# A change to a kernel

A Trainium2 kernel in raw Bass. Each change is traced through the code before it is run; then its result is given, and at the end why.

## The inputs

From the reference program:

~~~python
kernel_name = 'mk_macaron_d2_jaxref_r8_ed6a13'
~~~

The reference program's inputs, by name, type and shape:

~~~text
L0_attn_x: float32 [4, 256, 256]
L0_attn_Wq: float32 [2048, 256]
L0_attn_Wk: float32 [512, 256]
L0_attn_Wv: float32 [512, 256]
L0_attn_Wo: float32 [256, 2048]
L0_ffn_w_gate_up: float32 [2048, 256]
L0_ffn_w_down: float32 [256, 1024]
L1_attn_W_qkv: float32 [768, 256]
L1_attn_W_o: float32 [256, 256]
L1_ffn_gate_w: float32 [8, 256]
L1_ffn_w_gate: float32 [8, 256, 176]
L1_ffn_w_up: float32 [8, 256, 176]
L1_ffn_w_down: float32 [8, 176, 256]
L1_ffn_sw_gate: float32 [256, 704]
L1_ffn_sw_up: float32 [256, 704]
L1_ffn_sw_down: float32 [704, 256]
L1_ffn_shared_gate_w: float32 [256, 1]
~~~

## The kernel

This version passes the check below. Parts that the changes do not touch are left out, as marked.

~~~python
import math
from contextlib import ExitStack
import concourse.bass as bass
from concourse import mybir
P = 128
D = 256
KD = D // P
NB = 4
S = 256
TOK = NB * S
TT = TOK // P
HALF = TOK // 2
TPH = HALF // P
UPH = 2
# ... lines 15 to 36 left out
SC1 = DH1 ** -0.5
VC1 = DH1 + 1
NG1 = H1
BLK1 = 3
EPS = 1e-5
SX = 2.0 ** 6
SW = 2.0 ** 10
SH = 2.0 ** 5
SQ = 2.0 ** 4
SP = 2.0 ** 10
A_N, B_N, C_N, D_N = GLU + D, 4 * D, GLU, D
F32, F16, BF16, I32 = mybir.dt.float32, mybir.dt.float16, mybir.dt.bfloat16, mybir.dt.int32
# ... lines 49 to 59 left out
def macaron(nc, x_in, wa_in, wb_in, wc_in, wd_in, wg_in, rope0_in, rope1_in, mask_in, idf_in,
# ... lines 61 to 63 left out
    with ctx:
        def sb(name, shape, dt):
            return ctx.enter_context(nc.sbuf_tensor(name, shape, dt))
        def sem(name):
            return ctx.enter_context(nc.semaphore(name))
# ... lines 69 to 73 left out
        WA16 = WA[:, 0:A_N * JF].bitcast(F16).rearrange("p (c s n) -> p c s n", c=JF, s=2)
        WB16 = WB[:, 0:B_N * JF].bitcast(F16).rearrange("p (h s n) -> p h s n", h=H0, s=2)
        WC16 = WC[:, 0:C_N * JS].bitcast(F16).rearrange("p (c s n) -> p c s n", c=JS, s=2)
        WE16 = WE[:, 0:G_N * E].bitcast(F16).rearrange("p (e k s n) -> p e k s n", e=E, k=2, s=2)
        WN = WB[:, D_N * 9:D_N * 9 + N_N * (E + 1)]
        WN16 = WN[0:KH, 0:N_N * E].bitcast(F16).rearrange("p (e k s n) -> p e k s n", e=E, k=2, s=2)
        WD16 = WB[:, 0:D_N * 8].bitcast(F16).rearrange("p (c s n) -> p c s n", c=8, s=2)
        WGR = sb("WGR", [P, KD, 16], F32)
        WGS = sb("WGS", [P, 2, KD, 16], F16)
        X = sb("X", [P, TT, D], F32)
        XT = sb("XT", [P, 2, KD, TOK], F16)
# ... lines 85 to 92 left out
        NK0 = 2 * KV0 * HALF
        KVR = sb("KVR", [P, NK0 + 2 * TT * KV0 * P], F16)
        KT0 = KVR[:, 0:NK0].rearrange("p (s g t) -> p s g t", s=2, g=KV0)
# ... lines 96 to 102 stand in the diff
        QT0 = ARENA[:, 2560:3584].bitcast(F16).rearrange("p (a s n) -> p a s n", a=2, s=2)
# ... lines 104 to 110 stand in the diff
        RE = ROUT[:, 576:832].rearrange("p (a t n) -> p a t n", a=4, t=TPH)
        EQ = ROUT[:, 832:896].rearrange("p (k t e) -> p k t e", k=2, t=TPH)
        EX = ROUT[:, 896:960].rearrange("p (k t e) -> p k t e", k=2, t=TPH)
# ... lines 114 to 123 left out
        MSK = sb("MSK", [P, TT, E], F16)
# ... lines 125 to 136 left out
        MB1 = sb("MB1", [P, 2, 4], BF16)
        R1 = sb("R1", [P, 2, 4], F32)
        VB1 = WA[:, 0:TT * H1 * VC1].bitcast(F16).rearrange("p (s t h n) -> p s t h n", s=2, t=TT, h=H1)
# ... lines 140 to 142 left out
        XTB = WA[:, 5900:6412].bitcast(F16).rearrange("p (a s k t) -> p a s k t", a=2, s=2, k=KD)
        HTB = WA[0:KH, 6412:6924].bitcast(F16).rearrange("p (a s k t) -> p a s k t", a=2, s=2, k=2)
# ... lines 145 to 147 left out
        ROPE0 = sb("ROPE0", [P, 2, S], F32)
        ROPE1 = sb("ROPE1", [P, 2, 2, DH1], F32)
        MASK = sb("MASK", [P, P], BF16)
        IDH = sb("IDH", [P, P], F16)
        IDB = sb("IDB", [P, P], BF16)
        IDF = sb("IDF", [P, P], F32)
        ZERO = sb("ZERO", [P, P], F16)
        SWT = sb("SWT", [P, 1], F32)
        LNSP = sb("LNSP", [P, 1], F32)
        LNSP2 = sb("LNSP2", [P, 1], F32)
        TRI = sb("TRI", [P, E, E], F32)
        ONES = sb("ONES", [P, 512], F16)
        LOW = sb("LOW", [P, P], F16)
        PS = ctx.enter_context(nc.psum_tensor("PS", [P, 8, 512], F32))
# ... lines 162 to 198 left out
        pv_done, ot_hi, ot_lo, proj_done = sem("pv_done"), sem("ot_hi"), sem("ot_lo"), sem("proj_done")
        kz_zero, ones_set = sem("kz_zero"), sem("ones_set")
        qk1_in, v1_in, v1_hi, v1_lo = sem("qk1_in"), sem("v1_in"), sem("v1_hi"), sem("v1_lo")
# ... lines 202 to 208 stand in the diff
            if not isinstance(count, int) or count > 0:
                eng.wait_ge(semaphore, count)
        TILES = [JF, JF, JS, JS]
        STEPS = [0, 2 * JF, 4 * JF, 4 * JF + 2 * JS, 4 * JF + 4 * JS]
        GLU_TURN, GLU_OF = [0, 2, 3, 6], [0, 2, 3, 5]
        Y_SCALE = [0.5 / (SH * SW), 1.0 / (SQ * SW), 0.5 / (SH * SW), 0.5 / (SH * SW), 1.0 / (SQ * SW),
# ... lines 215 to 224 left out
        def y_ready(eng, phase, u):
# ... lines 226 to 229 left out
            elif phase == 1:
# ... lines 231 to 298 left out
        def run_glu(eng, f, hf, step, side, parts=(0, 99)):
# ... lines 300 to 309 left out
            with eng.Fori(1, pairs) as pair:
# ... lines 311 to 318 left out
        def lagged(i, x, k, n):
            if isinstance(i, int) and not 0 <= 4 * i + x - k < 4 * n:
                return None
            return (i - 1 if x < k else i), (x - k) % 4
        P0, P1 = H0 // 2, H1 // 4
        N_CONST = 3
        def half_of(q, hf):
            return slice(hf * HALF, (hf + 1) * HALF)
        def odd_bank(hf):
            return 2 * (1 - hf)
# ... lines 329 to 336 stand in the diff
            return 2 * hf + i if i < 2 else 4 + i
        @block.sync
        def _(sp):
# ... lines 340 to 358 left out
            for table in XS:
                t3 = table.rearrange("(a p) d -> p a d", p=P)
                sp.dma_start(t3[:, :, 0:D + 1], ROUT[:, 0:D + 1].rearrange("p (o n) -> p o n", o=1)
                             .broadcast_to([P, ROWS // P, D + 1])).then_inc(dma_z, 16)
# ... lines 363 to 370 left out
            def expert_blocks(m):
# ... lines 372 to 374 left out
                for b in range(NBK):
                    g = NBK * m + b
                    row = sp.value_load(TBL[0:1, 1, b:b + 1], min_val=0, max_val=ROWS // P - 1)
                    after(sp, xb_turned, g - 2)
                    after(sp, dix_done, g - 2)
# ... lines 380 to 392 left out
        def _(pool):
            pl = nc.gpsimd
            pl.memset(ZERO[:, :], 0.0).then_inc(zeroed, 1)
            pl.memset(ONES[:, :], 1.0).then_inc(zeroed, 1)
            pl.memset(NHALF[:, :], -0.5).then_inc(zeroed, 1)
            pl.memset(LNSP[:, :], math.log(SP)).then_inc(zeroed, 1)
            pl.memset(SWT[:, :], SW).then_inc(zeroed, 1)
            pool.wait_ge(zeroed, 5)
            def turn(n, hf, units=range(UPH)):
                for u in (UPH * hf + i for i in units):
                    c = norm_count(n, u)
                    pool.wait_ge(bn_done, 2 * c + 2)
                    pl.tensor_scalar(RSTD[:, u, 0, :], MV[:, u, :, 1], SX ** -2, EPS * SX ** -2,
                                     ALU.mult, ALU.add).then_inc(var_scaled, 1)
                    pool.wait_ge(var_scaled, c + 1)
                    pl.tensor_tensor(RSTD[:, u, 1, :], RSTD[:, u, 0, :], NHALF[:, :],
                                     ALU.pow).then_inc(rstd_done, 1)
            def split(c, raw, hi, lo, back):
# ... lines 411 to 415 left out
                pl.tensor_tensor(r, r, by.broadcast_to(list(r.shape)), ALU.mult).then_inc(w_scaled, 1)
                pool.wait_ge(w_scaled, c + 1)
                pl.tensor_tensor(share(lo, 1), r, share(hi, 1), ALU.subtract).then_inc(w_lo_pool, 1)
            def glu_step(f, hf, j, a):
# ... lines 420 to 422 left out
                if low_on_pool(f, hf, j):
                    pool.wait_ge(hid_hi, st + 1)
                    r = rows(f, j)
                    pl.tensor_tensor(HH[r, a, 1, :], T3[r, :], HH[r, a, 0, :], ALU.subtract).then_inc(hid_lo, 1)
# ... lines 427 to 432 left out
            def scatter(n, hf, tiles=range(TPH)):
                m = ROUTED.index((n, hf)) // 2
                pool.wait_ge(dma_z, 64)
                pool.wait_ge(idx_done, ROUTED.index((n, hf)) + 1)
                for t in (TPH * hf + i for i in tiles):
                    for k in range(2):
                        pl.indirect_dma_start(XS[m], bass.IndirectOffsetOnAxis(ap=IDX[:, k, t:t + 1], axis=0),
                                              XN[:, t // 2, t % 2, :], None,
                                              bounds_check=ROWS - 1).then_inc(scattered[hf], 16)
            def results(m, b):
# ... lines 443 to 445 left out
                pl.indirect_dma_start(YT, bass.IndirectOffsetOnAxis(ap=DIX[:, b:b + 1], axis=0), YB[:, g % 3, :], None,
                                      bounds_check=2 * ROWS + 2 * TOK - 1).then_inc(yb_out[g % 3], 16)
            def prepare1(i):
# ... lines 449 to 451 left out
                k6 = KZ1.rearrange("p (h e) t -> p h e t", e=2)
                rows = slice(P // 2, P) if i % 2 == 0 else slice(0, P // 2)
                heads = slice(i // 2 * H1 // 4, (i // 2 + 1) * H1 // 4)
                pl.memset(k6[rows, heads, i % 2, :], 0.0).then_inc(kz_zero, 1)
                pool.wait_ge(kz_zero, i + 1)
                if i == 3:
                    pool.wait_ge(down_done, STEPS[2])
                    pl.memset(VB1[:, 0, :, :, DH1:], 1.0).then_inc(ones_set, 1)
                    pool.wait_ge(ones_set, 1)
                    pl.memset(VB1[:, 1, :, :, DH1:], 0.0).then_inc(ones_set, 1)
                    pool.wait_ge(ones_set, 2)
            def rope_sine(r, a):
                pool.wait_ge(rope_swap, 2 * r + 2)
                t2 = T2[:, a, :].rearrange("p (b t) -> p b t", b=2)
                pl.tensor_tensor(t2, t2, ROPE0[:, 1:2, :].broadcast_to([P, 2, S]), ALU.mult).then_inc(rope_sin, 1)
            def rope_add(r, a):
                pool.wait_ge(rope_cos, r + 1)
                pool.wait_ge(rope_sin, r + 1)
                pl.tensor_tensor(T1[:, a, :], T1[:, a, :], T2[:, a, :], ALU.add).then_inc(rope_sum, 1)
            def step0(hf, p, x):
                st, r = NS0 * hf + 4 * p + x, RU * hf + KV0 + 2 * p
                more, before = not (isinstance(p, int) and p == P0 - 1), not (isinstance(p, int) and p == 0)
                if x == 0 and before:
                    rope_add(r + 1, 1)
                if x == 2 and more:
# ... lines 477 to 480 left out
                pl.tensor_tensor(pr, pr, rs.broadcast_to([P, 2, S]), ALU.mult).then_inc(norm_done, 1)
                if x % 2 and more:
                    rope_sine(r + 2 + x // 2, x // 2)
            def attention0(hf, n, th):
                for i in range(KV0 + 2):
                    rope_sine(RU * hf + i, i % 2)
                    rope_add(RU * hf + i, i % 2)
                    if i == (4 if hf else 2):
                        turn(n, th)
                for x in range(4):
                    step0(hf, 0, x)
                with pool.Fori(1, P0 - 1) as p:
# ... lines 493 to 496 left out
            def rotated1(t, a):
                pool.wait_ge(rope1_mul, 3 * t + 3)
                pl.tensor_tensor(T1[:, a, :], T1[:, a, :], T2[:, a, :], ALU.add).then_inc(rope1_sum, 1)
            def qk1_low(t, a):
                pool.wait_ge(qk1_hi, 2 * t + 2)
                t4 = T1[:, a, :].rearrange("p (h o n) -> p h o n", o=1, n=DH1)
                q4 = QK1[:, a, 0:H1, :].rearrange("p h (c s n) -> p h c s n", c=2, s=2)
                k4 = QK1[:, a, H1:, :].rearrange("p h (s c n) -> p h s c n", c=2, s=2)
                pl.tensor_tensor(q4[:, :, :, 1, :], t4[:, 0:H1].broadcast_to([P, H1, 2, DH1]),
# ... lines 506 to 511 stand in the diff
            pl.memset(ROUT[:, 0:D + 1], 0.0).then_inc(rows_zero, 1)
            pl.iota(IOT[:, :], [[1, 32]], base=0, channel_multiplier=0).then_inc(iota_done, 1)
            pl.iota(IDP[:, :], [[2 * P, ROWS // P + TT]], base=0, channel_multiplier=2).then_inc(iota_done, 1)
# ... lines 515 to 522 left out
            scatter(3, 1)
# ... lines 524 to 528 left out
                if i % 6 == 5:
                    prepare1(i // 6)
            turn(4, 0)
# ... lines 532 to 544 stand in the diff
                results(1, b)
        @block.scalar
        def _(act):
            sc = nc.scalar
            act.dma_start(IDF[:, :], idf_in).then_inc(dma_id, 16)
            act.dma_start(WGR[:, :, :], wg_in).then_inc(dma_wg, 16)
            act.dma_start(T3[:, 0:P], mask_in).then_inc(dma_mask, 16)
            def split(c, raw, hi, lo, back):
                after(act, w_lo, c - back + 1)
                after(act, w_lo_pool, c - back + 1)
                sc.activation(hi, raw, ACT.Copy, scale=SW).then_inc(w_hi, 1)
            def turn_high(n, hf):
                for u in range(UPH * hf, UPH * hf + UPH):
                    act.wait_ge(turned, turn_count(n, u) + 1)
                    sc.activation(XT[:, 0, :, u * S:(u + 1) * S],
                                  PS[:, turn_bank(n, u), :].rearrange("p (k t) -> p k t", k=KD),
                                  ACT.Copy).then_inc(turned_hi, 1)
            def routing(n, hf):
                m = ROUTED.index((n, hf))
                act.wait_ge(route_diff, m + 1)
                sc.activation(RE[:, 1, :, 0:E], RE[:, 0, :, 0:E], ACT.Exp).then_inc(route_act, 1)
                sc.activation(RE[:, 1, :, E:GATES], RL[:, :, E:GATES], ACT.Tanh, scale=0.5).then_inc(route_act, 1)
            def glu_step(f, hf, j, a):
# ... lines 568 to 575 left out
                after(act, gated, st)
# ... lines 577 to 579 left out
                sc.activation(T1[r, 0, :], PS[r, GATE[a], :], ACT.Tanh, scale=0.5 / (SX * SW)).then_inc(tanh_done, 1)
                if last_tile(f, j):
                    sc.activation(T1[r, 1, :], PS[P // 2:, GATE[a], :], ACT.Copy).then_inc(up_done, 1)
# ... lines 583 to 585 left out
                after(act, down_done, st if isinstance(j, int) and j == 0 else st - 1)
                sc.activation(HH[r, a, 0, :], T3[r, :], ACT.Copy).then_inc(hid_hi, 1)
# ... lines 588 to 593 left out
            def rope_swapped(r, bank, a):
                act.wait_ge(rope_in, r + 1)
                after(act, rope_sum, r - 1)
                lo, hi = slice(0, P // 2), slice(P // 2, P)
                sc.activation(T2[lo, a, :], PS[hi, bank, :], ACT.Copy).then_inc(rope_swap, 1)
                sc.activation(T2[hi, a, :], PS[lo, bank, :], ACT.Copy).then_inc(rope_swap, 1)
            def rope_high(r, a, hi):
                act.wait_ge(rope_sum, r + 1)
                sc.activation(hi, T1[:, a, :], ACT.Copy).then_inc(rope_hi, 1)
            def step0(hf, p, x):
                st, r = NS0 * hf + 4 * p + x, RU * hf + KV0 + 2 * p
                more, before = not (isinstance(p, int) and p >= P0 - 1), not (isinstance(p, int) and p in (0, P0))
                if lagged(p, x, 2, P0):
                    act.wait_ge(pt_done, st - 1)
                    after(act, pv_done, st - 3)
                    bank = odd_bank(hf) + 1 if x % 2 else 6
                    sc.activation(PT0[:, x % 2, 0, :], PS[:, bank, :], ACT.Copy, scale=SP).then_inc(pt_hi, 1)
                if lagged(p, x, 0, P0):
                    act.wait_ge(shift_done, st + 1)
                    bank = odd_bank(hf) if x % 2 else 5
                    for qt in range(2):
                        sc.activation(PR0[:, x % 2, qt * S:(qt + 1) * S], PS[:, bank, qt * S:(qt + 1) * S],
                                      ACT.Exp, bias=ST[:, x % 2, 1, qt:qt + 1], scale=SC0 / SQ ** 2,
                                      accum_out=ST[:, x % 2, 2, qt:qt + 1]).then_inc(exp_done, 1)
                if lagged(p, x, 3, P0):
                    act.wait_ge(pv_done, st - 2)
                    sc.activation(OT0[:, 1 - x % 2, 0, :], PS[:, OB, 0:S], ACT.Copy, scale=1 / SP).then_inc(ot_hi, 1)
# ... lines 621 to 628 left out
            def attention0(hf, n, th):
                r = RU * hf
                def value_high(i):
                    t = TPH * hf + i
                    act.wait_ge(v_in, t + 1)
                    sc.activation(V0[:, 0, t, :], PS[:, value_bank(hf, i), :], ACT.Copy,
                                  scale=SQ / (SX * SW)).then_inc(v_hi, 1)
# ... lines 636 to 657 left out
                with act.Fori(1, P0 - 1) as p:
# ... lines 659 to 662 left out
            def values1_high(hf, i, t):
                act.wait_ge(v1_in, t + 1)
                sc.activation(VB1[:, 0, t, :, 0:DH1], PS[:, v_bank(hf, i), 0:D].rearrange("p (h n) -> p h n", n=DH1),
                              ACT.Copy, scale=SQ / (SX * SW)).then_inc(v1_hi, 1)
            def qk1_high(hf, t, a):
# ... lines 668 to 673 left out
                sc.activation(q4[:, :, :, 0, :], t4[:, 0:H1].broadcast_to([P, H1, 2, DH1]),
                              ACT.Copy).then_inc(qk1_hi, 1)
                sc.activation(k4[:, :, 0, :, :], t4[:, H1:].broadcast_to([P, H1, 2, DH1]),
                              ACT.Copy).then_inc(qk1_hi, 1)
            def copies1(hf, i, t):
                act.wait_ge(qk1_turned, t + 1)
                q = PS[:, TURN1B, :].bitcast(F16).rearrange("p (h t) -> p h t", t=P)
                k = PS[P // 2:, TURN1B + 1, :].bitcast(F16).rearrange("p (h t) -> p h t", t=P)
                sc.activation(QT1[:, :, ds(i * P, P)], q, ACT.Copy).then_inc(q1_copied, 1)
                act.wait_ge(k1_copied, t + 1)
                sc.activation(KZ1.rearrange("p (h e) t -> p h e t", e=2)[P // 2:, :, 1, ds(i * P, P)], k,
                              ACT.Copy).then_inc(q1_copied, 1)
            def expert_blocks(m):
                def tokens_high(b):
                    g = NBK * m + b
                    act.wait_ge(xb_turned, g + 1)
                    after(act, gu_done, g - 1)
                    sc.activation(XTB[:, g % 2, 0], PS[:, TXB, 0:2 * P].rearrange("p (k t) -> p k t", k=KD),
                                  ACT.Copy).then_inc(xtb_hi, 1)
                def gate_tanh(b):
                    g = NBK * m + b
                    act.wait_ge(gu_done, g + 1)
                    after(act, gu_gated, g - 1)
                    sc.activation(T1[:, g % 2, 0:I_EXP], PS[:, GUB[g % 2], 0:I_EXP], ACT.Tanh,
                                  scale=0.5 / (SX * SW)).then_inc(gu_tanh, 1)
                def result(b):
                    g = NBK * m + b
                    act.wait_ge(ye_done, g + 1)
                    after(act, yb_out[g % 3], 16 * slot_uses(g))
                    sc.activation(YB[:, g % 3, :], PS[:, YBK[g % 2], 0:D], ACT.Copy,
                                  scale=0.5 / (SH * SW)).then_inc(ye_copied, 1)
                def hidden_high(b):
                    g = NBK * m + b
                    act.wait_ge(he_turned, g + 1)
                    after(act, ye_done, g - 1)
                    sc.activation(HTB[:, g % 2, 0], PS[0:KH, THB, 0:2 * P].rearrange("p (k t) -> p k t", k=2),
                                  ACT.Copy).then_inc(htb_hi, 1)
                tokens_high(0)
                tokens_high(1)
                for i in range(NBK + 2):
# ... lines 714 to 719 left out
                    if i + 2 < NBK:
                        tokens_high(i + 2)
                    if m == 0 and 2 <= i < 18 and i % 2 == 0:
# ... lines 723 to 750 stand in the diff
                    qk1_high(1, TPH + i, i % 2)
                act.wait_ge(kz_zero, 4)
                for i in range(TPH):
# ... lines 754 to 772 left out
            sc.activation(LNSP2[:, :], LNSP[:, :], ACT.Tanh).then_inc(table, 1)
# ... lines 774 to 777 left out
            sc.activation(WGS[:, 0, :, :], WGR[:, :, :], ACT.Copy, scale=SW).then_inc(wg_hi, 1)
# ... lines 779 to 802 left out
        def _(dve):
            v = nc.vector
            def split(c, raw, hi, lo, back):
                dve.wait_ge(w_hi, c + 1)
                v.scalar_tensor_tensor(share(lo, 0), share(raw, 0), SW, share(hi, 0), ALU.mult,
                                       ALU.subtract).then_inc(w_lo, 1)
# ... lines 809 to 855 left out
            def turn_norm(n, hf, units=range(UPH)):
                if n == 4:
                    dve.wait_ge(scattered[hf], 16 * 2 * TPH)
                for u in (UPH * hf + i for i in units):
                    dve.wait_ge(rstd_done, norm_count(n, u) + 1)
                    for t in range(2):
                        v.tensor_scalar(XN[:, u, t, 0:D], X[:, 2 * u + t, :], MV[:, u, t, 0:1],
                                        RSTD[:, u, 1, t:t + 1], ALU.subtract, ALU.mult).then_inc(xn_done, 1)
            def turn_low(n, hf):
                for u in range(UPH * hf, UPH * hf + UPH):
                    dve.wait_ge(turned_hi, turn_count(n, u) + 1)
                    v.tensor_tensor(XT[:, 1, :, u * S:(u + 1) * S],
                                    PS[:, turn_bank(n, u), :].rearrange("p (k t) -> p k t", k=KD),
                                    XT[:, 0, :, u * S:(u + 1) * S], ALU.subtract).then_inc(turned_lo, 1)
# ... lines 870 to 876 left out
            def routing_ranks(n, hf):
# ... lines 878 to 886 left out
                v.tensor_tensor(RE[:, 0, :, 0:E], l, per_expert(m), ALU.subtract).then_inc(route_diff, 1)
# ... lines 888 to 947 left out
            def glu_step(f, hf, j, a):
# ... lines 949 to 959 left out
                scale = 0.5 * SH / (SX * SW) ** 2
# ... lines 961 to 968 left out
                if not low_on_pool(f, hf, j):
                    dve.wait_ge(hid_hi, st + 1)
                    v.tensor_tensor(HH[r, a, 1, :], T3[r, :], HH[r, a, 0, :], ALU.subtract).then_inc(hid_lo, 1)
# ... lines 972 to 998 left out
            def expert_blocks(m):
                def tokens_low(b):
                    g = NBK * m + b
                    dve.wait_ge(xtb_hi, g + 1)
                    v.tensor_tensor(XTB[:, g % 2, 1], PS[:, TXB, 0:2 * P].rearrange("p (k t) -> p k t", k=KD),
                                    XTB[:, g % 2, 0], ALU.subtract).then_inc(xtb_lo, 1)
# ... lines 1005 to 1014 left out
                def hidden_low(b):
                    g = NBK * m + b
                    dve.wait_ge(htb_hi, g + 1)
                    v.tensor_tensor(HTB[:, g % 2, 1], PS[0:KH, THB, 0:2 * P].rearrange("p (k t) -> p k t", k=2),
                                    HTB[:, g % 2, 0], ALU.subtract).then_inc(htb_lo, 1)
# ... lines 1020 to 1037 left out
            def rope_cosine(r, bank, a):
                dve.wait_ge(rope_swap, 2 * r + 2)
                after(dve, rope_lo, r - 1)
                v.tensor_tensor(T1[:, a, :].rearrange("p (b t) -> p b t", b=2),
                                PS[:, bank, :].rearrange("p (b t) -> p b t", b=2),
                                ROPE0[:, 0:1, :].broadcast_to([P, 2, S]), ALU.mult).then_inc(rope_cos, 1)
            def rope_low(r, a, lo, hi):
                dve.wait_ge(rope_hi, r + 1)
                v.tensor_tensor(lo, T1[:, a, :], hi, ALU.subtract).then_inc(rope_lo, 1)
            def step0(hf, p, x):
                st, r = NS0 * hf + 4 * p + x, RU * hf + KV0 + 2 * p
                more, before = not (isinstance(p, int) and p >= P0 - 1), not (isinstance(p, int) and p in (0, P0))
                if lagged(p, x, 0, P0):
                    dve.wait_ge(scores, st + 1)
                    bank = odd_bank(hf) if x % 2 else 5
# ... lines 1053 to 1065 left out
                if lagged(p, x, 2, P0):
                    dve.wait_ge(pt_hi, st - 1)
                    bank = odd_bank(hf) + 1 if x % 2 else 6
                    v.scalar_tensor_tensor(PT0[:, x % 2, 1, :], PS[:, bank, :], SP, PT0[:, x % 2, 0, :], ALU.mult,
                                           ALU.subtract).then_inc(pt_lo, 1)
# ... lines 1071 to 1073 left out
                if lagged(p, x, 3, P0):
                    dve.wait_ge(ot_hi, st - 2)
                    v.scalar_tensor_tensor(OT0[:, 1 - x % 2, 1, :], PS[:, OB, 0:S], 1 / SP, OT0[:, 1 - x % 2, 0, :],
                                           ALU.mult, ALU.subtract).then_inc(ot_lo, 1)
            def attention0(hf, n, th):
                r = RU * hf
                def value_low(i):
                    t = TPH * hf + i
                    dve.wait_ge(v_hi, t + 1)
                    v.scalar_tensor_tensor(V0[:, 1, t, :], PS[:, value_bank(hf, i), :], SQ / (SX * SW),
                                           V0[:, 0, t, :], ALU.mult, ALU.subtract).then_inc(v_lo, 1)
# ... lines 1085 to 1113 left out
                with dve.Fori(1, P0 - 1) as p:
# ... lines 1115 to 1118 left out
            def rotate1(hf, i, t):
# ... lines 1120 to 1124 left out
                v.tensor_tensor(T1[:, a, :].rearrange("p (h n) -> p h n", n=DH1), ps.rearrange("p (h n) -> p h n", n=DH1),
                                ROPE1[:, i % 2:i % 2 + 1, 0, :].broadcast_to([P, 2 * H1, DH1]),
                                ALU.mult).then_inc(rope1_mul, 1)
                for e in range(2):
                    v.tensor_tensor(t2[:, :, :, e], p2[:, :, :, 1 - e],
                                    sn[:, :, :, e].broadcast_to([P, 2 * H1, DH1 // 2]),
                                    ALU.mult).then_inc(rope1_mul, 1)
            def values1_low(hf, i, t):
                dve.wait_ge(v1_hi, t + 1)
                v.scalar_tensor_tensor(VB1[:, 1, t, :, 0:DH1],
                                       PS[:, v_bank(hf, i), 0:D].rearrange("p (h n) -> p h n", n=DH1),
                                       SQ / (SX * SW), VB1[:, 0, t, :, 0:DH1], ALU.mult,
                                       ALU.subtract).then_inc(v1_lo, 1)
            def copies1(hf, i, t):
                dve.wait_ge(qk1_turned, t + 1)
                k = PS[0:P // 2, TURN1B + 1, :].bitcast(F16).rearrange("p (h t) -> p h t", t=P)
                v.tensor_copy(KZ1.rearrange("p (h e) t -> p h e t", e=2)[0:P // 2, :, 0, ds(i * P, P)],
                              k).then_inc(k1_copied, 1)
            def step1(hf, p, q):
                g = NG1 * hf + 4 * p + q
# ... lines 1145 to 1170 stand in the diff
            def attention1():
                def half(hf):
                    for p in range(2):
                        for q in range(4):
                            step1(hf, p, q)
                            if (hf, p) == (0, 0) and q < 2:
                                turn_stats(4, 1, (q,))
                            if hf == 0 and p and q in (1, 3):
                                turn_norm(4, 1, (q // 2,))
                            if hf and (p, q) == (0, 0):
# ... lines 1181 to 1189 stand in the diff
                            turn_low(4, 1)
                def rotate(i):
                    dve.wait_ge(qk1_lo, 2 * (TPH + i) - 2)
                    rotate1(1, i, TPH + i)
                dve.wait_ge(kz_zero, 4)
                for i in range(TPH):
                    after(dve, qk1_lo, 2 * i - 2)
# ... lines 1197 to 1222 left out
            v.tensor_copy(IDH[:, :], IDF[:, :]).then_inc(narrowed, 1)
            v.tensor_copy(IDB[:, :], IDF[:, :]).then_inc(narrowed, 1)
# ... lines 1225 to 1228 left out
            v.tensor_copy(MASK[:, :], T3[:, 0:P]).then_inc(narrowed, 1)
# ... lines 1230 to 1233 left out
            v.scalar_tensor_tensor(WGS[:, 1, :, :], WGR[:, :, :], SW, WGS[:, 0, :, :], ALU.mult,
                                   ALU.subtract).then_inc(wg_lo, 1)
# ... lines 1236 to 1269 left out
        def _(pe):
            te = nc.tensor
            def product(dst, left, right, first=True, last=True):
                for n, (a, b) in enumerate(PASSES):
                    ins = te.matmul(dst, left(a), right(b), start=first and n == 0, stop=last and n == 2,
                                    skip_group_check=True)
                return ins
            def turn(n, hf):
                for u in range(UPH * hf, UPH * hf + UPH):
                    if n == 5:
                        pe.wait_ge(o1_done, NG1 * (hf + 1))
                    else:
                        pe.wait_ge(xn_done, 2 * norm_count(n, u) + 2)
                    for t in range(2):
                        for k in range(KD):
                            src = O1S[:, 2 * u + t, k * P:(k + 1) * P] if n == 5 else XN[:, u, t, k * P:(k + 1) * P]
                            ins = te.transpose(PS[:, turn_bank(n, u), k * S + t * P:k * S + (t + 1) * P], src, IDF[:, :])
                    ins.then_inc(turned, 1)
# ... lines 1288 to 1300 left out
            def prefix(n, hf):
# ... lines 1302 to 1305 left out
                te.matmul(out8[:, 0:TPH * E], LOW[:, :], mine.rearrange("p t e -> p (t e)"), start=True, stop=False,
                          skip_group_check=True)
# ... lines 1308 to 1431 left out
            def step0(hf, p, x):
                st, r = NS0 * hf + 4 * p + x, RU * hf + KV0 + 2 * p
                a = x % 2
                if lagged(p, x, 0, P0):
# ... lines 1436 to 1439 left out
                    bank = odd_bank(hf) if a else 5
                    for qt in range(2):
# ... lines 1442 to 1444 left out
                        if qt == 0:
                            te.matmul(PS[:, bank, P:S], IDB[:, :], MASK[:, :], start=False, stop=True,
                                      skip_group_check=True)
                    ins.then_inc(scores, 1)
                if lagged(p, x, 2, P0):
                    pe.wait_ge(norm_done, st - 1)
                    after(pe, pt_lo, st - 3)
                    bank = odd_bank(hf) + 1 if a else 6
# ... lines 1453 to 1466 left out
                if item := lagged(p, x, 4, P0):
                    pp, xx = item
# ... lines 1469 to 1475 left out
            def attention0(hf, n, th):
# ... lines 1477 to 1486 left out
                for i in range(KV0):
                    after(pe, rope_cos, r + i - 1)
# ... lines 1489 to 1494 left out
                    elif i == 0:
# ... lines 1496 to 1505 left out
                turn(n, th)
# ... lines 1507 to 1514 left out
                with pe.Fori(1, P0 - 1) as p:
# ... lines 1516 to 1530 left out
            def turn_qk(hf, t, a):
                pe.wait_ge(qk1_lo, 2 * t + 2)
                for x in range(H1):
                    src = QK1[:, a, :, :].rearrange("p h n -> p (h n)")[:, x * P:(x + 1) * P]
                    dst = PS[:, TURN1B + x // (H1 // 2), :].bitcast(F16)
# ... lines 1536 to 1593 stand in the diff
                        step1(hf, 0, q)
                        if q == 0 and hf:
                            prefix(6, 0)
                    with pe.Fori(1, P1 - 1) as p:
                        for q in range(4):
# ... lines 1599 to 1607 stand in the diff
                        pe.wait_ge(turned_lo, turn_count(5, u) + 1)
                        for t in range(2):
                            for k in range(KD):
# ... lines 1611 to 1624 left out
                for i in range(TPH):
                    after(pe, q1_copied, 2 * i)
# ... lines 1627 to 1630 left out
                        pe.wait_ge(v1_lo, i + 1)
                        values1(0, i + 2, i + 2)
                pe.wait_ge(q1_copied, 2 * TPH)
# ... lines 1634 to 1640 stand in the diff
                values1(1, 1, TPH + 1)
                output(0)
                turn_tile(0)
# ... lines 1644 to 1650 left out
                turn(6, 0)
                turn_tile(2)
                route_logits(6, 0)
# ... lines 1654 to 1660 stand in the diff
            def left_down(f, hf):
                return lambda: None, lambda: last_down(f, hf)
            def last_steps0():
# ... lines 1664 to 1666 left out
            def keep_busy(n):
                for _ in range(n):
                    te.matmul(PS[:, GATE[0], :], ZERO[:, :], ONES[:, :],
# ... lines 1670 to 1673 left out
            turn(0, 0)
# ... lines 1675 to 1686 left out
            turn(4, 0)
# ... lines 1688 to 1724 left out
def _tables(np):
    f = np.float32
    scale = f(SQ / (SX * SW))
# ... lines 1728 to 1761 left out
~~~

## The check

Each version is built for the chip and then run in the instruction-level simulator with its race detector on. The run must end, and the outputs must be finite and agree with the reference within bounds. A version can fail by a data race, a semaphore race, a deadlock, NaN or inf, wrong values, a read of memory that it has not written, or a refusal by the build. The simulator fills memory that was never written with NaN and refuses most reads of bytes that still belong to an earlier tile.

## Change 1, to the kernel above

~~~diff
--- before.py
+++ after.py
@@ -96,7 +96,7 @@
         V0 = KVR[:, NK0:].rearrange("p (s t n) -> p s t n", s=2, t=TT)
         KZ1 = KVR[:, 0:H1 * HALF].rearrange("p (h t) -> p h t", h=H1)
         QT1 = KVR[:, H1 * HALF:].rearrange("p (h t) -> p h t", t=HALF)
-        ARENA = sb("ARENA", [P, 3584], F32)
+        ARENA = sb("ARENA", [P, 4608], F32)
         PR0 = ARENA[:, 0:1024].rearrange("p (a n) -> p a n", a=2)
         PT0 = ARENA[:, 1024:2048].bitcast(F16).rearrange("p (a s n) -> p a s n", a=2, s=2)
         OT0 = ARENA[:, 2048:2560].bitcast(F16).rearrange("p (a s n) -> p a s n", a=2, s=2)
@@ -104,7 +104,7 @@
         HH = ARENA[:, 0:1024].bitcast(F16).rearrange("p (a s n) -> p a s n", a=2, s=2)
         QK1 = ARENA[:, 0:2048].bitcast(F16).rearrange("p (a h n) -> p a h n", a=2, h=2 * H1)
         PR1 = ARENA[:, 0:1536].rearrange("p (a n) -> p a n", a=2)
-        PT1 = ARENA[:, 1536:3072].bitcast(F16).rearrange("p (a s n) -> p a s n", a=2, s=2)
+        PT1 = ARENA[:, 1536:4608].bitcast(F16).rearrange("p (a s n) -> p a s n", a=4, s=2)
         ROUT = sb("ROUT", [P, 1536], F32)
         RC = ROUT[:, 0:512].rearrange("p (a t e f) -> p a t e f", a=2, t=TPH, e=E)
         RL = ROUT[:, 512:576].rearrange("p (t n) -> p t n", t=TPH)
@@ -202,7 +202,7 @@
         rope1_mul, rope1_sum, qk1_hi, qk1_lo = (sem(n) for n in ("rope1_mul", "rope1_sum", "qk1_hi", "qk1_lo"))
         qk1_turned, q1_copied, k1_copied = sem("qk1_turned"), sem("q1_copied"), sem("k1_copied")
         scores1, shift1_done, shifted1 = (sem(n) for n in ("scores1", "shift1_done", "shifted1"))
-        exp1_done, pt1_done, pt1_hi, pt1_lo = (sem(n) for n in ("exp1_done", "pt1_done", "pt1_hi", "pt1_lo"))
+        exp1_done, pt1_hi, pt1_lo = (sem(n) for n in ("exp1_done", "pt1_hi", "pt1_lo"))
         pv1_done, recip1_done, o1_done, proj1_done = (sem(n) for n in ("pv1_done", "recip1_done", "o1_done", "proj1_done"))
         block = ctx.enter_context(nc.Block())
         def after(eng, semaphore, count):
@@ -329,8 +329,8 @@
         QK1B, TURN1B = 4, 6
         def v_bank(hf, i):
             return 2 * hf + i % 2
-        def pt1_part(a, s, i):
-            return PT1[:, a, s, i * BLK1 * P:(i + 1) * BLK1 * P]
+        def exp_bank(a):
+            return 4 + 2 * a
         def up_bank(f, a):
             return UP + a
         def value_bank(hf, i):
@@ -506,6 +506,21 @@
                                  q4[:, :, :, 0, :], ALU.subtract).then_inc(qk1_lo, 1)
                 pl.tensor_tensor(k4[:, :, 1, :, :], t4[:, H1:].broadcast_to([P, H1, 2, DH1]),
                                  k4[:, :, 0, :, :], ALU.subtract).then_inc(qk1_lo, 1)
+            def step1(hf, p, q):
+                g = NG1 * hf + 4 * p + q
+                pool.wait_ge(exp1_done, g + 1)
+                pl.tensor_tensor(PT1[:, q, 1, :], PR1[:, q % 2, :], PT1[:, q, 0, :], ALU.subtract).then_inc(pt1_lo, 1)
+            def half1(hf):
+                for p in range(2):
+                    for q in range(4):
+                        step1(hf, p, q)
+                        if (hf, p) == (0, 0) and q < 2:
+                            turn(4, 1, (q,))
+                        if hf and p * 4 + q in (3, 5, 7):
+                            scatter(6, 0, ((p * 4 + q) // 2 - 1,))
+                with pool.Fori(2, P1) as p:
+                    for q in range(4):
+                        step1(hf, p, q)
             turn(0, 0)
             split(*split_a(0))
             split(*split_a(1))
@@ -532,13 +547,14 @@
             for i in range(TPH):
                 rotated1(i, i % 2)
                 qk1_low(i, i % 2)
-            turn(4, 1)
+            half1(0)
             for i in range(TPH):
                 rotated1(TPH + i, i % 2)
                 qk1_low(TPH + i, i % 2)
                 if i == 1:
                     turn(6, 0)
-            scatter(6, 0)
+            half1(1)
+            scatter(6, 0, (3,))
             run_glu(pool, 3, 0, glu_step, glu_side)
             scatter(6, 1)
             for b in range(NBK):
@@ -723,28 +739,25 @@
                         split(*split_d(i // 2 - 1))
             def step1(hf, p, q):
                 g = NG1 * hf + 4 * p + q
-                if lagged(p, q, 2, P1):
-                    after(act, pv1_done, g - 3)
-                    for i in range(2):
-                        act.wait_ge(pt1_done, 2 * g - 3 + i)
-                        sc.activation(pt1_part(q % 2, 0, i), PS[:, 6 + i, 0:BLK1 * P], ACT.Copy).then_inc(pt1_hi, 1)
-                if lagged(p, q, 0, P1):
-                    act.wait_ge(shifted1, g + 1)
-                    bank = 4 if q % 2 else 2 * hf
-                    sc.activation(PR1[:, q % 2, :].rearrange("p (b n) -> p b n", b=2),
-                                  PS[:, bank:bank + 2, 0:384], ACT.Exp, bias=LNSP[:, :],
-                                  scale=SC1 / SQ ** 2).then_inc(exp1_done, 1)
+                act.wait_ge(shifted1, g + 1)
+                bank = exp_bank(q % 2)
+                after(act, pv1_done, g - 3)
+                sc.activation(PT1[:, q, 0, :].rearrange("p (b n) -> p b n", b=2), PS[:, bank:bank + 2, 0:384], ACT.Exp,
+                              bias=LNSP[:, :], scale=SC1 / SQ ** 2).then_inc(pt1_hi, 1)
+                after(act, pt1_lo, g - 1)
+                sc.activation(PR1[:, q % 2, :].rearrange("p (b n) -> p b n", b=2), PS[:, bank:bank + 2, 0:384], ACT.Exp,
+                              bias=LNSP[:, :], scale=SC1 / SQ ** 2).then_inc(exp1_done, 1)
             def attention1():
                 def half(hf):
                     for q in range(4):
                         step1(hf, 0, q)
-                    with act.Fori(1, P1) as p:
+                    with act.Fori(1, P1 - 1) as p:
                         for q in range(4):
                             step1(hf, p, q)
-                    step1(hf, P1, 0)
+                    for q in range(4):
+                        step1(hf, P1 - 1, q)
                     if hf == 0:
                         turn_high(4, 1)
-                    step1(hf, P1, 1)
                     turn_high(5, hf)
                 def high(i):
                     values1_high(1, i, TPH + i)
@@ -1145,26 +1158,16 @@
                 a = q % 2
                 if lagged(p, q, 0, P1):
                     dve.wait_ge(scores1, g + 1)
-                    bank = 4 if a else 2 * hf
+                    bank = 2 * hf
                     for qt, cols in ((0, slice(0, P)), (1, slice(P, 3 * P))):
                         v.tensor_reduce(MB1[:, a, 2 * qt:2 * qt + 2], PS[:, bank:bank + 2, cols], AX.X, ALU.max,
                                         negate=True).then_inc(shift1_done, 1)
-                item, turned_item = lagged(p, q, 3, P1), lagged(p, q, 2, P1)
-                def low(i):
-                    dve.wait_ge(pt1_hi, 2 * g - 3 + i)
-                    v.tensor_tensor(pt1_part(a, 1, i), PS[:, 6 + i, 0:BLK1 * P], pt1_part(a, 0, i),
-                                    ALU.subtract).then_inc(pt1_lo, 1)
-                if turned_item:
-                    low(0)
-                if item:
+                if item := lagged(p, q, 3, P1):
                     b = 1 - a
                     o = PS[:, odd_bank(hf) + b, 0:128].rearrange("p (t n) -> p t n", t=4)
                     r1 = R1[:, b, :].rearrange("p (t n) -> p t n", n=1)
                     dve.wait_ge(pv1_done, g - 2)
                     v.reciprocal(r1, o[:, :, DH1:VC1]).then_inc(recip1_done, 1)
-                if turned_item:
-                    low(1)
-                if item:
                     dve.wait_ge(recip1_done, g - 2)
                     v.tensor_tensor(O1S[:, TPH * hf:TPH * hf + 4, ds((4 * item[0] + item[1]) * DH1, DH1)],
                                     o[:, :, 0:DH1], r1.broadcast_to([P, 4, DH1]), ALU.mult).then_inc(o1_done, 1)
@@ -1181,9 +1184,11 @@
                                 routing_slots(6, 0)
                             if hf and (p, q) == (1, 0):
                                 routing_weights(6, 0)
-                    with dve.Fori(2, P1) as p:
+                    with dve.Fori(2, P1 - 1) as p:
                         for q in range(4):
                             step1(hf, p, q)
+                    for q in range(4):
+                        step1(hf, P1 - 1, q)
                     for q in range(3):
                         step1(hf, P1, q)
                         if (hf, q) == (0, 0):
@@ -1536,58 +1541,68 @@
                     y = x % (H1 // 2)
                     ins = te.transpose(dst[:, y * P:(y + 1) * P], src, IDH[:, :])
                 ins.then_inc(qk1_turned, 1)
+            def diagonal(bank):
+                return PS[:, bank, 0:BLK1 * P].rearrange("p (b n) -> p b n", b=BLK1)[:, 0:BLK1:2, :]
+            def twice(x):
+                return x.rearrange("p (o n) -> p o n", o=1).broadcast_to([P, 2, P])
             def scores_of(hf, p, q):
-                bank = 4 if q % 2 else 2 * hf
-                after(pe, exp1_done, NG1 * hf + 4 * p + q - 1)
                 for i in range(2):
+                    bank = 2 * hf + i
                     for qt, c0 in ((0, 0), (1, P)):
-                        te.matmul(PS[:, bank + i, c0:c0 + (qt + 1) * P],
+                        te.matmul(PS[:, bank, c0:c0 + (qt + 1) * P],
                                   QT1[:, 2 * p + q // 2, i * S + qt * P:i * S + (qt + 1) * P],
                                   KZ1[:, 4 * p + q, i * S:i * S + (qt + 1) * P], start=qt == 0, stop=False,
                                   skip_group_check=True)
-                        ins = te.matmul(PS[:, bank + i, 2 * c0:2 * c0 + P], IDB[:, :], MASK[:, :], start=False,
-                                        stop=False, skip_group_check=True)
+                    ins = te.matmul(diagonal(bank), IDB[:, :], twice(MASK[:, :]), start=False, stop=True,
+                                    skip_group_check=True)
                 ins.then_inc(scores1, 1)
+            def turned_scores(hf, p, q):
+                after(pe, exp1_done, NG1 * hf + 4 * p + q - 1)
+                for i in range(2):
+                    bank = exp_bank(q % 2) + i
+                    for kt in range(2):
+                        te.matmul(PS[:, bank, 2 * kt * P:2 * P + kt * P],
+                                  KZ1[:, 4 * p + q, i * S + kt * P:i * S + (kt + 1) * P],
+                                  QT1[:, 2 * p + q // 2, i * S + kt * P:(i + 1) * S], start=kt == 0, stop=False,
+                                  skip_group_check=True)
+                    te.matmul(diagonal(bank), MASK[:, :], twice(IDB[:, :]), start=False, stop=False,
+                              skip_group_check=True)
             def step1(hf, p, q):
                 g = NG1 * hf + 4 * p + q
                 a = q % 2
-                bank = 4 if a else 2 * hf
-                if lagged(p, q, 2, P1):
-                    pe.wait_ge(exp1_done, g - 1)
+                if lagged(p, q, 0, P1):
+                    pe.wait_ge(shift1_done, 2 * g + 2)
                     for i in range(2):
-                        after(pe, pt1_lo, 2 * g - 5 + i)
-                        for j in range(BLK1):
-                            ins = te.transpose(PS[:, 6 + i, j * P:(j + 1) * P],
-                                               PR1[:, a, (BLK1 * i + j) * P:(BLK1 * i + j + 1) * P], IDF[:, :])
-                        ins.then_inc(pt1_done, 1)
-                if item := lagged(p, q, 3, P1):
-                    h, b = 4 * item[0] + item[1], 1 - a
-                    pe.wait_ge(pt1_lo, 2 * g - 4)
+                        bank = exp_bank(a) + i
+                        for qt in range(2):
+                            shift = MB1[:, a, 2 * qt + i:2 * qt + i + 1].broadcast_to([P, P])
+                            ins = te.matmul(PS[:, bank, qt * P:(1 + 2 * qt) * P], shift,
+                                            twice(IDB[:, :]) if qt else IDB[:, :], start=False, stop=qt == 1,
+                                            skip_group_check=True)
+                    ins.then_inc(shifted1, 1)
+                ahead = (p, q + 1) if q < 3 else (p + 1, 0)
+                more = lagged(ahead[0], ahead[1], 0, P1)
+                if more:
+                    scores_of(hf, *ahead)
+                if item := lagged(p, q, 2, P1):
+                    h, b = 4 * item[0] + item[1], a
+                    pe.wait_ge(pt1_lo, g - 1)
+                    after(pe, o1_done, g - 3)
                     for i in range(2):
                         for qt in range(2):
                             for kt in range(qt + 1):
                                 blk = BLK1 * i + qt + kt
                                 c0 = (2 * i + qt) * 32
                                 ins = product(PS[:, odd_bank(hf) + b, c0:c0 + VC1],
-                                              lambda s: PT1[:, b, s, blk * P:(blk + 1) * P],
+                                              lambda s: PT1[:, item[1], s, blk * P:(blk + 1) * P],
                                               lambda s: VB1[:, s, TPH * hf + 2 * i + kt, h, :], kt == 0, kt == qt)
                     ins.then_inc(pv1_done, 1)
-                if lagged(p, q, 0, P1):
-                    pe.wait_ge(shift1_done, 2 * g + 2)
-                    for i in range(2):
-                        for qt, c0 in ((0, 0), (1, P)):
-                            n = (qt + 1) * P
-                            ins = te.matmul(PS[:, bank + i, c0:c0 + n], IDB[:, :],
-                                            MB1[:, a, 2 * qt + i:2 * qt + i + 1].broadcast_to([P, n]),
-                                            start=False, stop=qt == 1, skip_group_check=True)
-                    ins.then_inc(shifted1, 1)
-                if q < 3 and lagged(p, q, 0, P1):
-                    scores_of(hf, p, q + 1)
-                elif q == 3 and lagged(p + 1, 0, 0, P1):
-                    scores_of(hf, p + 1, 0)
+                if more:
+                    turned_scores(hf, *ahead)
             def attention1():
                 def half(hf):
                     scores_of(hf, 0, 0)
+                    turned_scores(hf, 0, 0)
                     for q in range(4):
                         if q == 3 and hf:
                             pe.wait_ge(idx_done, 3)
@@ -1599,9 +1614,9 @@
                             step1(hf, p, q)
                     for q in range(4):
                         step1(hf, P1 - 1, q)
-                    step1(hf, P1, 0)
                     if hf == 0:
                         turn(4, 1)
+                    step1(hf, P1, 0)
                     step1(hf, P1, 1)
                 def output(hf):
                     for u in range(UPH * hf, UPH * hf + UPH):
@@ -1634,7 +1649,6 @@
                 half(0)
                 pe.wait_ge(turned_lo, turn_count(4, 3) + 1)
                 queries_keys1(1, 0, TPH)
-                step1(0, P1, 2)
                 queries_keys1(1, 1, TPH + 1)
                 turn(5, 0)
                 values1(1, 0, TPH)
@@ -1654,7 +1668,6 @@
                 turn_tile(3)
                 pe.wait_ge(q1_copied, 2 * TT)
                 half(1)
-                step1(1, P1, 2)
                 turn(5, 1)
                 output(1)
             nothing = (lambda: None, lambda: None)
~~~

### Trace

1. Hunks in order.
 - ARENA grows from 3584 to 4608 F32 columns (4 KiB per partition).
 - PT1 becomes `a=4` over columns 1536:4608.
 - Semaphore `pt1_done` goes; `pt1_part` is replaced by `exp_bank(a) = 4 + 2 * a`.
 - Pool gains `step1` and `half1`: it makes the low part of PT1, takes over `turn(4, 1)` per unit, and spreads `scatter(6, 0)`.
 - ACT takes Exp twice, into PT1 high (`pt1_hi`) and PR1 (`exp1_done`).
 - DVE keeps the maximum and the output division; its loop splits at P1-1.
 - PE computes plain scores in banks 2hf, 2hf+1 and transposed scores in 4..7, adds the shift to the latter, and does PV at lag 2. `turn(4, 1)` moves before `step1(hf, P1, 0)`, and both `step1(.., P1, 2)` calls go.

2. Shapes. QK1 holds 2048 fp16 per slot and `turn_qk` turns H1 blocks of 128, so H1=16, DH1=16, P1=4, NG1=16. PT1: 3072 F32 columns are 6144 fp16 = 4 x 2 x 768. A slot holds 6 blocks of 128; the index `q` is 0..3. PR1 is 2 x 768 F32. Sizes agree. The total of SBUF cannot be formed from the printed lines.

3. Is the block layout of the transposed scores what PV expects? `2 * kt * P:2 * P + kt * P` gives 0:256 for kt=0 (q tiles 0, 1) and 256:384 for kt=1 (q tile 1). So blocks are (k0,q0), (k0,q1), (k1,q1), with k on partitions. PV uses `blk = BLK1 * i + qt + kt`: 0, 1, 2 for the same pairs, as the left operand, which a matmul takes transposed. The layouts match. `diagonal` picks blocks 0 and 2, right in both layouts.

4. Mask and shift. Left MASK with right identity gives MASK transposed, as needed with k on partitions. The shift has the broadcast MB1 column as left and identity as right: out[m, n] = MB1[n], one value per query column. qt=0 covers 0:128, and qt=1 covers 128:384 with identity twice, both blocks of q tile 1. Values are right. The output there is written as [128, 256] against a [128, 2, 128] moving operand; element counts agree, but no printed line shows the builder's comparison of the two.

5. PSUM bits. `start=kt == 0` clears the bank's bits and writes 0:256; kt=1 without start finds clear bits at 256:384 and overwrites, as the Trainium skill's PSUM page describes. Mask and shift then accumulate where bits are set. In the plain banks, qt=0 starts, qt=1 overwrites 128:384, and the mask follows. No accumulation meets a stale bit.

6. Bank reuse, with g as the running index. At PE step g, `scores_of` for g+1 follows `shift1_done, 2 * g + 2`, so DVE has read item g. `turned_scores` for g' waits `exp1_done` >= g'-1, so item g'-2, on the same bank pair, has been read by both Exps. g'=2 waits for 1, g'=9 for 8, g'=15 for 14. PV of item g-2 uses bank parity a and waits `o1_done` >= g-3, meaning item g-4 was divided out; DVE's lag 3 reads `1 - a`, the same parity. Reads and writes meet on no bank.

7. PT1 and PR1 reuse. ACT at g waits `pv1_done` >= g-3, so item g-4, the last user of slot q, is consumed. PR1 slot q%2 waits `pt1_lo` >= g-1, so Pool has read item g-2. Pool waits `exp1_done` >= g+1; the earlier Exp into the high part is ahead on ACT, whose queue the Trainium skill calls strict FIFO, with the second Exp's increment behind it. PE's `pt1_lo` >= g-1 covers item g-2. All three counts are exact.

8. MB1 slot a is rewritten at DVE step g. PE's shift for g-2 precedes `scores_of` for g on PE, and matmuls complete in program order, so `scores1` >= g+1 orders the rewrite.

9. Can it stall? PE step g issues shift(g), scores(g+1), PV(g-2), turned(g+1). DVE step g needs scores(g) from PE step g-1 and PV(g-3), also from PE step g-1. PV(g-2) needs Pool's item g-2, ACT's item g-2 and division g-4, all of earlier steps. ACT item g needs PV(g-4), from PE step g-2. No cycle. At the end, PV items 14 and 15 come at P1,0 and P1,1; DVE's three P1 steps divide 13, 14, 15. The removed third PE call has nothing left to do.

10. Loops. ACT covers p = 0, Fori 1..2, 3. Pool covers 0, 1, Fori 2..3. DVE covers 0, 1, Fori 2, 3. PE covers 0, Fori 1..2, 3, then its tail. Each gives 16 items per half.

11. `turn(4, 1)`. DVE's `turn_stats(4, 1, (q,))` follows its step (0,0,q); Pool's `turn` follows the same item; DVE needs the result at p=1. PE's turn now precedes PV of item 14. Its banks are not printed, but in the old order it ran while item 15 awaited Exp in 4, 5, with 6, 7 and 2, 3 still in use, which leaves 0, 1. Those were read by DVE before `shift1_done` 32, which PE has passed. ACT's `turn_high(4, 1)` follows Exp 15 and needs only that turn.

12. Does PV at lag 2 overtake `pe.wait_ge(idx_done, 3)`, which still stands before q == 3? At hf=1, q=2, PV writes bank 0, and the routing prefix may lie there (its bank is left out). DVE runs `routing_slots(6, 0)` after step (0,0), then step (0,1). PE's q=1 step waits `shift1_done` 36, from that later DVE step, and q=2 waits 38 before PV. DVE's queue order puts the prefix reads first. The early write is ordered, as far as the printed lines reach.

13. Starts of halves. Before half 0, `q1_copied` 8 means QK1 tiles were rotated and banks 4..7 read; before half 1, 16 does the same. So writing 4, 5 and then 6, 7 earlier is covered. After half 0, `queries_keys1` enters bank 4 once PV 15 has waited `pt1_lo` 16, which implies `exp1_done` 16. `values1(1, ..)` in banks 2, 3 follows `turn(5, 0)`, which waits `o1_done` 16.

14. ARENA aliases. QK1 covers 0:2048, over PR1 and part of PT1 slot 0. ACT's next writes there wait `rope1_sum`, from Pool after its lows, and follow `turn_high(5, 0)`, behind all PV. VB1's low part was ordered by the old DVE `pt1_lo`; now PE's `shift1_done` wait, later on DVE, stands before PV.

15. Scatter tiles: 3, 5, 7 give 0, 1, 2, then (3,) once; the total is unchanged, and each call waits `idx_done` 3, which depends on no Pool work after item 19. The operands of Pool's `step1` are SBUF only.

16. Weighing: no fault found. The riskiest access is PV into bank 0 at (1, 0, 2), closed by `pe.wait_ge(shift1_done, 2 * g + 2)`. What remains is the shift operand's shape at the build, SBUF space, and the unseen prefix bank. The forecast is a pass.

Verdict before the run: it passes the check (chance of passing: 73 in 100).

### Result

The version passed the check. It also gave the right result on a Trainium2 chip.

## Why change 1 passed

A near version failed with a data race:

~~~text
PsumBankConflict: PSUM bank conflict (core 0): PE WRITE(PS) and the earlier DVE READ(PS) both use PSUM bank 2, partitions 0-31, and nothing orders them: the earlier instruction is DVE instruction #1016 and engine PE is only synchronized with DVE instructions through #1014.
Prior Instruction I-5634 : DVE TensorTensor wait:S[recip1_done]>=13 out=[dt.float32@WA_set+2496:[[9216, 128], [256, 4], [1, 16]]] in=[dt.float32@PS_set+1024:[[4096, 128], [32, 4], [1, 16]], dt.float32@R1_set:[[8, 128], [1, 4], [0, 16]]] op=AluOpType.mult  update:S[o1_done]++1
[cut]
~~~

From that version to this one:

~~~diff
--- before.py
+++ after.py
@@ -1588,4 +1588,5 @@
                     h, b = 4 * item[0] + item[1], a
                     pe.wait_ge(pt1_lo, g - 1)
+                    after(pe, o1_done, g - 3)
                     for i in range(2):
                         for qt in range(2):
~~~

The riskiest point is the tail of half 0. A PV product writes `PS[:, odd_bank(hf) + b, ...]` while DVE may still be dividing the item two before it out of that bank.

For item indices up to 15, PE step g first waits `shift1_done, 2 * g + 2`. DVE makes that increment behind its division of item g-4, so the order comes free. At `step1(hf, P1, 0)` g is 16. `lagged(p, q, 0, P1)` is then none, so no shift wait is issued, yet PV of item 14 goes to bank 2 (`odd_bank(0)` is 2, b is 0). DVE divides item 12 from bank 2 at its step 15, after the reductions that gave PE its last wait. `pe.wait_ge(pt1_lo, g - 1)` does not reach DVE's division of item g-4.

The message fits. The DVE read waits `recip1_done` >= 13, so it is item 12, at `PS_set+1024`, which is bank 2. PE is ordered only through #1014, likely the last reduction, while the read is #1016. The PE write is not named; item 14's PV is likely.

`after(pe, o1_done, g - 3)` asks for 13 there, which is the division of item 12, and for 14 at the next step. The rule, from the message and the PSUM page, is that two engines on one bank and quadrant must be ordered.

The trace in hindsight. Step 6 decided it. It quotes `o1_done` >= g-3 and rightly reads it as item g-4 divided out. At g=16 that is 13, the wait the near version lacked. The step does not say that the shift wait disappears at the tail. Step 16 names another access as riskiest, which the near run does not bear out.



Step 14's "wait `rope1_sum`" rests on left-out lines of `qk1_high`, and step 11's bank choice is inferred. The result settles the doubts of step 16: the build took the shift operand, SBUF sufficed, and no conflict with the prefix bank was reported.

To carry over. When a pipelined loop drops a stage in its tail, list the orderings that stage's wait gave other stages for free, and check that each PSUM bank reuse in the tail is still ordered behind the reading engine.
